# A change to a kernel

A Trainium2 kernel in raw Bass. Each change is traced through the code before it is run; then its result is given, and at the end why.

## The inputs

The reference program's inputs, by name, type and shape:

~~~text
x: float32 [2, 2048, 512]
itok_B_0_15: int32 [2]
itok_B_0_7: int32 [2]
L0_cond_down_W: float32 [128, 512]
L0_cond_down_b: float32 [128]
L0_cond_up_W: float32 [512, 128]
L0_cond_up_b: float32 [512]
L0_cond_expert_W: float32 [16, 128, 128]
L0_cond_expert_b: float32 [16, 128]
L0_cond_domain_emb: float32 [16, 128]
L0_cond_ln_gamma: float32 [512]
L0_cond_ln_beta: float32 [512]
L1_cond_Wi: float32 [8, 512, 2048]
L1_cond_bi: float32 [8, 2048]
L1_cond_Wo: float32 [8, 2048, 512]
L1_cond_bo: float32 [8, 512]
L1_cond_gamma: float32 [8, 512]
L1_cond_beta: float32 [8, 512]
~~~

## The kernel

This version passes the check below. Parts that the changes do not touch are left out, as marked.

~~~python
from contextlib import ExitStack
import concourse.bass as bass
from concourse import mybir
ALU = mybir.AluOpType
ACT = mybir.ActivationFunctionType
F32 = mybir.dt.float32
F32R = mybir.dt.float32r
I32 = mybir.dt.int32
P = 128
BATCH, SEQ, D = 2, 2048, 512
A = 128
FF = 2048
E0, E1 = 16, 8
EPS0, EPS1 = 1e-5, 1e-12
TOK = 512
SUB = TOK // P
HALF = TOK // 2
KD = D // P
CH = FF // P
BLK = 32
TILES = BATCH * SEQ // TOK
PER_BATCH = SEQ // TOK
WI_AHEAD, WO_AHEAD = 4, 2
WI_RING, WO_RING, H_RING = 4, 4, 4
UP_AT, NORM_AT, TURN_AT, SPLIT_AT = (4, 6, 8, 10), (5, 7, 9, 11), (6, 8, 10, 12), (7, 9, 11, 13)
WARM = (4, 2)
EARLY = 4
LATE = 6
def adapter_ffn(nc, xT_d, x_d, ids_d, down_d, upW_d, exp_d, vec0_d, w_d, bi_d, vec1_d, out_d):
    with ExitStack() as ctx:
        def sb(name, shape, dt=F32):
            return ctx.enter_context(nc.sbuf_tensor(name, shape, dt))
        def sem(name):
            return ctx.enter_context(nc.semaphore(name))
        w_raw = sb("w_raw", [P, CH, 2, D])
        wi = sb("wi", [P, WI_RING, 2, KD, P], F32R)
        wo = sb("wo", [P, WO_RING, 2, D], F32R)
        x1t = [sb(f"x1t{i}", [P, 2, KD, TOK], F32R) for i in range(2)]
        rows = sb("rows", [P, 2, SUB, D])
        h = sb("h", [P, H_RING, 2, TOK], F32R)
        xt_raw = sb("xt_raw", [P, KD, TOK])
        xt = sb("xt", [P, 2, 2, TOK], F32R)
        hid = sb("hid", [P, 2, TOK], F32R)
        down_w = sb("down_w", [P, 2, KD, A], F32R)
        up_w = sb("up_w", [P, 2, D], F32R)
        exp_t = w_raw[:, CH - 1, 0, 0:A]
# ... lines 47 to 49 left out
        bi_now = sb("bi_now", [P, 2, CH])
        down_raw = sb("down_raw", [P, D])
        up_raw = rows[:, 1, 0, :]
        exp_raw = sb("exp_raw", [P, BATCH, 2 * A + 3])
        down_b = exp_raw[:, 0, A:A + 1]
        exp_off = [fold_w[:, b, 1, 0:A] for b in range(BATCH)]
        ident = sb("ident", [P, P])
        up_b = sb("up_b", [P, BATCH, D])
        vec0 = sb("vec0", [P, 2, D])
        g0, be0 = vec0[:, 0, :], vec0[:, 1, :]
        vec1 = sb("vec1", [P, BATCH, 3, D])
        bi = sb("bi", [P, BATCH, CH])
        hid_b = sb("hid_b", [P, BATCH])
        flags = sb("flags", [1, 2 * BATCH])
        ones = rows[:, 1, 1, 0:P]
        up_b_raw = rows[:, 1, 3, :]
        fold_copy = [rows[:, 1, 1 + b, :] for b in range(BATCH)]
        valid = sb("valid", [P, 3, BATCH])
        ids = sb("ids", [1, 4, BATCH], I32)
        idx = sb("idx", [1, 2, BATCH], I32)
        warm = sb("warm", [P, 1])
        neghalf = sb("neghalf", [P, 1])
        stats = [sb(f"stats{i}", [P, SUB, 6]) for i in range(2)]
        mv = [sb(f"mv{i}", [P, SUB, 2]) for i in range(2)]
        var = [sb(f"var{i}", [P, SUB]) for i in range(2)]
        rstd = [sb(f"rstd{i}", [P, SUB]) for i in range(2)]
        ps_h = ctx.enter_context(nc.psum_tensor("ps_h", [P, 2, TOK], F32))
        acc = ctx.enter_context(nc.psum_tensor("acc", [P, SUB, D], F32))
        ps0 = ctx.enter_context(nc.psum_tensor("ps0", [P, 2, TOK], F32))
        def xt_part(u, k):
            return xt[:, k % 2, :, :]
        def fold_bank(b):
            return ps0[:, 0, :] if b else ps_h[:, 1, :]
        def first_gelu(s):
            return w_raw[:, CH - 1, 1, s * P:(s + 1) * P]
        def first_expert(s):
            return w_raw[:, CH - 2, 0, s * P:(s + 1) * P]
        def half(j):
            return slice(j // 2 * HALF, (j // 2 + 1) * HALF)
        def pair(j):
            return slice(j % 2 * 2, j % 2 * 2 + 2)
        def h_slot(t, c):
            return x1t[0][:, :, c - CH + 2, :] if t == TILES - 1 and c >= CH - 2 else h[:, c % H_RING, :, :]
        def wo_slot(t, c):
            return x1t[0][:, :, c - CH + KD, :] if t == TILES - 1 and c >= CH - 2 else wo[:, c % WO_RING, :, :]
        def hidden_bank(t, c):
            return acc[:, c - 2, :] if isinstance(t, int) and t == 0 and c in (2, 3) else ps_h[:, c % 2, :]
        ids_landed = sem("ids_landed")
        exp_hi, exp_off_ready, act_step = sem("exp_hi"), sem("exp_off_ready"), sem("act_step")
        ones_ready, exp_t_ready, hid_b_ready = sem("ones_ready"), sem("exp_t_ready"), sem("hid_b_ready")
        hid_first, mid_done, mid_ready = sem("hid_first"), sem("mid_done"), sem("mid_ready")
        valid_ready = sem("valid_ready")
        flags_ready, flags_spread = sem("flags_ready"), sem("flags_spread")
        down_landed, up_landed, up_b_landed = sem("down_landed"), sem("up_landed"), sem("up_b_landed")
        bias_copied = sem("bias_copied")
        fold_copied = sem("fold_copied")
        exp_landed = [sem(f"exp_landed{b}") for b in range(BATCH)]
        fold_exp_landed = sem("fold_exp_landed")
        gamma_landed, beta_landed = sem("gamma_landed"), sem("beta_landed")
        wi_first = [sem(f"wi_first{c}") for c in range(EARLY)]
        bi_landed = [sem(f"bi_landed{b}") for b in range(BATCH)]
        ffn_landed = [sem(f"ffn_landed{b}") for b in range(BATCH)]
        xt_first = [sem(f"xt_first{k}") for k in range(KD)]
# ... lines 113 to 130 left out
        down_done = sem("down_done")
# ... lines 132 to 144 left out
        res_ready = sem("res_ready")
        def wait(eng, s, value):
            if not isinstance(value, int) or value > 0:
                eng.wait_ge(s, value)
        def ahead(t, bt, bu, c):
            return (t, bt, c) if c < CH else (t + 1, bu, c - CH)
        def for_tiles(tile):
            for t in range(TILES):
                tile(t, t % 2, t // PER_BATCH, (t + 1) // PER_BATCH if t + 1 < TILES else None)
        block = ctx.enter_context(nc.Block())
        @block.sync
        def _(sp):
            sp.dma_start(ids[:, 0:2, :], ids_d.rearrange("p (i b) -> p i b", b=BATCH)).then_inc(ids_landed, 16)
            sp.wait_ge(idx_ready, 1)
            e0 = [sp.value_load(idx[0:1, 0, b:b + 1], min_val=0, max_val=E0 - 1) for b in range(1)]
            sp.dma_start(exp_raw[:, 0, 0:A + 3], exp_d[e0[0], :, 0:A + 3]).then_inc(exp_landed[0], 16)
            sp.dma_start(up_b_raw, vec0_d[:, 0, :]).then_inc(up_b_landed, 16)
            sp.dma_start(up_raw, upW_d).then_inc(up_landed, 16)
            def first_xt(j):
                sp.dma_start(xt_raw[:, pair(j), half(j)], xT_d[0, :, pair(j), half(j)]).then_inc(xt_first[j], 16)
            def first_rows(s):
                sp.dma_start(rows[:, 0, s, :], x_d[0, s, :, :]).then_inc(rows_landed[s], 16)
            first_rows(0)
            first_rows(1)
            sp.dma_start(vec0[:, 0, :], vec0_d[:, 1, :]).then_inc(gamma_landed, 16)
            first_xt(2)
            first_xt(3)
            sp.dma_start(vec0[:, 1, :], vec0_d[:, 2, :]).then_inc(beta_landed, 16)
            sp.dma_start(exp_raw[:, 0, A + 3:], exp_d[e0[0], :, A + 3:]).then_inc(fold_exp_landed, 16)
            first_rows(2)
            first_rows(3)
            sp.wait_ge(idx_ready, 2)
            e1 = [sp.value_load(idx[0:1, 1, b:b + 1], min_val=0, max_val=E1 - 1) for b in range(BATCH)]
            def load_w(b, c):
                sp.dma_start(w_raw[:, c, :, :], w_d[e1[b], c, :, :, :]).then_inc(w_landed[c], 16)
            def load_ffn(b):
                sp.dma_start(vec1[:, b, :, :], vec1_d[e1[b], :, :, :].to_broadcast([P, 3, D])).then_inc(ffn_landed[b], 16)
            for c in range(EARLY):
                sp.dma_start(w_raw[:, c, 0, :], w_d[e1[0], c, :, 0, :]).then_inc(wi_first[c], 16)
            e01 = sp.value_load(idx[0:1, 0, 1:2], min_val=0, max_val=E0 - 1)
            sp.dma_start(exp_raw[:, 1, A + 1:], exp_d[e01, :, A + 1:]).then_inc(exp_landed[1], 16)
            for b in range(BATCH):
                sp.dma_start(bi[:, b, :], bi_d[e1[b], :, :]).then_inc(bi_landed[b], 16)
            for c in (0, 1):
                sp.dma_start(w_raw[:, c, 1, :], w_d[e1[0], c, :, 1, :]).then_inc(w_landed[c], 16)
            sp.wait_ge(down_done, KD)
            sp.dma_start(xt_raw[:, :, :], xT_d[1, :, :, :]).then_inc(xt_landed, 16)
            for c in range(2, EARLY):
                sp.dma_start(w_raw[:, c, 1, :], w_d[e1[0], c, :, 1, :]).then_inc(w_landed[c], 16)
            for c in range(EARLY, 8):
                load_w(0, c)
# ... lines 196 to 202 left out
            sp.wait_ge(up_w_ready, 1)
            sp.wait_ge(valid_ready, 1)
            sp.wait_ge(fold_done, 2)
            sp.wait_ge(up_b_ready, 2)
            sp.wait_ge(fold_split, 2)
            for s in range(SUB):
                sp.wait_ge(xb_ready, s + 1)
                sp.dma_start(rows[:, 1, s, :], x_d[1, s, :, :]).then_inc(rows_landed[s], 16)
            load_ffn(1)
            def load_xt(u):
                sp.wait_ge(xt_split, KD * (u - 1))
                sp.dma_start(xt_raw[:, :, :], xT_d[u, :, :, :]).then_inc(xt_landed, 16)
            def store_y(t, s, parity):
                sp.wait_ge(y_ready, SUB * t + s + 1)
                sp.dma_start(out_d[t, s, :, :], rows[:, parity, s, :]).then_inc(y_stored[s], 16)
            def load_rows(u, s, parity):
                sp.wait_ge(y_stored[s], 16 * (u - 1))
                sp.dma_start(rows[:, parity, s, :], x_d[u, s, :, :]).then_inc(rows_landed[s], 16)
            def turn(t, parity, xt_too):
                if xt_too:
                    load_xt(t + 2)
                store_y(t - 1, 0, 1 - parity)
                for s in range(1, SUB):
                    store_y(t - 1, s, 1 - parity)
                    load_rows(t + 1, s - 1, 1 - parity)
                load_rows(t + 1, SUB - 1, 1 - parity)
# ... lines 229 to 240 left out
            for s in range(SUB):
                sp.wait_ge(y_stored[s], 16 * TILES)
        @block.gpsimd
        def _(pool):
# ... lines 245 to 249 left out
            def wi_rest(t, c):
                pool.wait_ge(wi_hi, CH * t + c + 1)
                slot = wi[:, c % WI_RING, :, :, :]
                pool.tensor_tensor(slot[:, 1], w_raw[:, c, 0, :].rearrange("p (k i) -> p k i", k=KD),
                                   slot[:, 0].bitcast(F32), ALU.subtract).then_inc(wi_lo, 1)
            def wo_rest(t, c):
                pool.wait_ge(wo_hi, CH * t + c + 1)
                slot = wo_slot(t, c)
                pool.tensor_tensor(slot[:, 1], w_raw[:, c, 1, :], slot[:, 0].bitcast(F32),
                                   ALU.subtract).then_inc(wo_lo, 1)
            def inverse_root(blk, t, s):
                pool.wait_ge(var_ready[blk], SUB * t + s + 1)
                pool.tensor_tensor(rstd[blk][:, s:s + 1], var[blk][:, s:s + 1], neghalf[:, :],
                                   ALU.pow).then_inc(rstd_ready[blk], 1)
            def add_up_bias(u, bu, s, parity):
                pool.wait_ge(rows_landed[s], 16 * (u + 1))
                pool.sem_inc(rows_seen, 1)
                r = rows[:, parity, s, :]
                pool.tensor_tensor(r, r, up_b[:, bu, :], ALU.add).then_inc(xb_ready, 1)
            def add_out_bias(u, bu, s, parity):
                pool.wait_ge(turned, SUB * u + s + 1)
                pool.sem_inc(turned_seen, 1)
                r = rows[:, parity, s, :]
                pool.tensor_tensor(r, r, vec1[:, bu, 0, :], ALU.add).then_inc(res_ready, 1)
            pool.wait_ge(valid_ready, 1)
            pool.wait_ge(const_ready, 3)
            for b in range(BATCH):
                pool.tensor_scalar(exp_off[b], ident[:, :], valid[:, 1, b:b + 1], None, ALU.mult).then_inc(exp_off_ready, 1)
            def add_raw_bias(s):
                pool.wait_ge(rows_landed[s], 16)
                pool.sem_inc(rows_seen, 1)
                pool.wait_ge(xb_ready, s)
                r = rows[:, 0, s, :]
                pool.tensor_tensor(r, r, up_b_raw, ALU.add).then_inc(xb_ready, 1)
            def up_bias(b):
                pool.wait_ge(bias_copied, b + 1)
                pool.tensor_tensor(up_b[:, b, :], up_b[:, b, :], up_b_raw, ALU.add).then_inc(up_b_ready, 1)
            def expert_weights(b):
                pool.wait_ge(exp_hi, b + 1)
                pool.wait_ge(exp_off_ready, b + 1)
                pool.tensor_tensor(exp_w[b], exp_w[b], exp_off[b].bitcast(F32),
                                   ALU.add).then_inc(exp_w_ready, 1)
            def fold_rest(b):
                pool.wait_ge(fold_copied, b + 1)
                pool.tensor_tensor(fold_w[:, b, 1, :], fold_copy[b], fold_w[:, b, 0, :].bitcast(F32),
                                   ALU.subtract).then_inc(fold_split, 1)
            pool.wait_ge(up_b_landed, 16)
            add_raw_bias(1)
            inverse_root(0, 0, 0)
            add_raw_bias(2)
            expert_weights(0)
            inverse_root(0, 0, 1)
            wi_rest(0, 0)
            wi_rest(0, 1)
            add_raw_bias(3)
            expert_weights(1)
            wi_rest(0, 2)
            inverse_root(0, 0, 2)
            wi_rest(0, 3)
            inverse_root(0, 0, 3)
            wo_rest(0, 0)
            wo_rest(0, 1)
            up_bias(0)
            fold_rest(0)
            fold_rest(1)
            pool.wait_ge(ffn_landed[0], 16)
            def tile(t, parity, bt, bu):
                more = bu is not None
                for c in range(CH):
# ... lines 319 to 327 left out
                    if more and c in NORM_AT:
                        inverse_root(0, t + 1, NORM_AT.index(c))
                    if more or c + WO_AHEAD < CH:
                        wo_rest(*ahead(t, bt, bu, c + WO_AHEAD)[::2])
# ... lines 332 to 337 left out
                        pool.wait_ge(ffn_landed[1], 16)
            for_tiles(tile)
            t = TILES - 1
            for s in range(SUB):
                inverse_root(1, t, s)
        @block.scalar
        def _(act):
            act.dma_start(down_raw[:, :], down_d).then_inc(down_landed, 16)
            for j in (0, 1):
                act.dma_start(xt_raw[:, pair(j), half(j)], xT_d[0, :, pair(j), half(j)]).then_inc(xt_first[j], 16)
            act.wait_ge(const_ready, 2)
            act.activation(warm[:, :], neghalf[:, :], ACT.Gelu)
            def xt_round(u, k):
                act.wait_ge(xt_landed, 16 * u)
                act.wait_ge(down_done, KD * u + k - 1)
                act.activation(xt_part(u, k)[:, 0], xt_raw[:, k, :], ACT.Copy).then_inc(xt_hi, 1)
            def hidden_bias(b):
                act.wait_ge(valid_ready, 1)
                act.wait_ge(exp_landed[b], 16)
                act.activation(hid_b[:, b:b + 1], exp_raw[:, b, A + 1:A + 2], ACT.Identity, scale=valid[:, 0, b:b + 1],
                               bias=exp_raw[:, b, A + 2:A + 3]).then_inc(hid_b_ready, 1)
            def first_hidden(s):
                act.wait_ge(down_done, s // 2 * 2 + 2)
                act.activation(first_gelu(s), ps0[:, s // 2, s * P:(s + 1) * P], ACT.Gelu,
                               bias=down_b).then_inc(hid_first, 1)
            def first_mid(s):
                act.wait_ge(hid_b_ready, 1)
                act.wait_ge(mid_done, s + 1)
                act.activation(first_expert(s), ps_h[:, s % 2, 0:P], ACT.Identity,
                               bias=hid_b[:, 0:1]).then_inc(mid_ready, 1)
            def hidden(u):
                act.wait_ge(down_done, KD * (u + 1))
                act.activation(hid[:, 0, :], ps0[:, 0, :], ACT.Gelu, bias=down_b)
                act.activation(ps0[:, 0, :], ps0[:, 0, :], ACT.Gelu, bias=down_b).then_inc(hid_hi, 1)
            def fold_round(b):
                act.wait_ge(fold_done, b + 1)
                act.activation(fold_w[:, b, 0, :], fold_bank(b), ACT.Copy).then_inc(fold_hi, 1)
                act.activation(fold_copy[b], fold_bank(b), ACT.Copy).then_inc(fold_copied, 1)
            def x1t_round(u, s, parity):
                act.wait_ge(turned, SUB * u + s + 1)
                act.activation(x1t[parity][:, 0, :, s * P:(s + 1) * P],
                               ps0[:, s % 2, :].rearrange("p (k i) -> p k i", k=KD), ACT.Copy).then_inc(x1t_hi, 1)
            def wi_round(t, bt, c):
                if isinstance(t, int) and t == 0 and c < EARLY:
                    act.wait_ge(wi_first[c], 16)
                else:
                    act.wait_ge(w_landed[c], 16 * (bt + 1))
                wait(act, mm1_done, CH * t + c - WI_RING + 1)
                act.activation(wi[:, c % WI_RING, 0, :, :],
                               w_raw[:, c, 0, :].rearrange("p (k i) -> p k i", k=KD), ACT.Copy).then_inc(wi_hi, 1)
            def wo_round(t, bt, c):
                act.wait_ge(w_landed[c], 16 * (bt + 1))
                if t == TILES - 1 and c >= CH - 2:
                    act.wait_ge(mm1_done, CH * t)
                else:
                    wait(act, mm2_done, SUB * (CH * t + c - WO_RING + 1))
                act.activation(wo_slot(t, c)[:, 0, :], w_raw[:, c, 1, :], ACT.Copy).then_inc(wo_hi, 1)
            def gelu(t, c, parity):
                first = isinstance(t, int) and t == 0
                if c == 0 and first:
                    act.wait_ge(bi_landed[0], 16)
                elif c == 0:
                    act.wait_ge(bi_now_ready, t)
                act.wait_ge(mm1_done, CH * t + c + 1)
                bias = bi[:, 0, c:c + 1] if first else bi_now[:, parity, c:c + 1]
                bank = hidden_bank(t, c)
                act.activation(h_slot(t, c)[:, 0, :], bank, ACT.Gelu, bias=bias)
                act.activation(bank, bank, ACT.Gelu, bias=bias).then_inc(gelu_done, 1)
            def expert_scale(b, landed):
                act.wait_ge(valid_ready, 1)
                act.wait_ge(landed, 16)
                act.activation(exp_w[b], exp_raw[:, b, A + 3:], ACT.Identity,
                               scale=valid[:, 0, b:b + 1]).then_inc(exp_hi, 1)
            def expert_bias(b):
                wait(act, bias_done, b)
                act.wait_ge(hid_b_ready, b + 1)
                act.activation(exp_b[:, 0, :], hid_b[:, b:b + 1].to_broadcast([P, P]), ACT.Copy).then_inc(act_step, 1)
                act.wait_ge(act_step, b + 1)
                act.activation(exp_b[:, 1, :], exp_b[:, 0, :].bitcast(F32), ACT.Identity, scale=-1.0,
                               bias=hid_b[:, b:b + 1]).then_inc(exp_b_ready, 1)
            def copy_bias(b, bank):
                act.wait_ge(bias_done, b + 1)
                act.activation(up_b[:, b, :], bank, ACT.Copy).then_inc(bias_copied, 1)
            hidden_bias(0)
            first_hidden(0)
            first_hidden(1)
            first_mid(0)
            first_mid(1)
            expert_bias(0)
            first_hidden(2)
            first_hidden(3)
            first_mid(2)
            first_mid(3)
            expert_scale(0, fold_exp_landed)
            x1t_round(0, 0, 0)
            wi_round(0, 0, 0)
            wi_round(0, 0, 1)
            wi_round(0, 0, 2)
            x1t_round(0, 1, 0)
            fold_round(0)
            wi_round(0, 0, 3)
            hidden_bias(1)
            expert_scale(1, exp_landed[1])
            fold_round(1)
            copy_bias(0, ps0[:, 1, :])
            expert_bias(1)
            for c in range(WO_AHEAD):
                wo_round(0, 0, c)
            x1t_round(0, 2, 0)
            x1t_round(0, 3, 0)
            xt_round(1, 0)
            xt_round(1, 1)
            for c in range(EARLY):
                gelu(0, c, 0)
            copy_bias(1, ps0[:, 1, :])
            def tile(t, parity, bt, bu):
                more = bu is not None
                for c in range(CH):
                    if more and c in SPLIT_AT:
                        x1t_round(t + 1, SPLIT_AT.index(c), 1 - parity)
                    if more and c in (0, 1) and not (isinstance(t, int) and t == 0 and c == 0):
                        xt_round(t + 1, 2 * c)
# ... lines 460 to 472 left out
            for_tiles(tile)
        @block.vector
        def _(dve):
            steps = [0]
            def step(ins):
                steps[0] += 1
                ins.then_inc(setup_step, 1)
                dve.wait_ge(setup_step, steps[0])
            dve.memset(ones, 1.0).then_inc(ones_ready, 1)
            dve.wait_ge(ids_landed, 16)
            dve.tensor_scalar(idx[:, 0, :], ids[:, 0, :], 0.0, float(E0 - 1), ALU.max, ALU.min).then_inc(idx_ready, 1)
            step(dve.tensor_scalar(ids[:, 2, :], ids[:, 1, :], 0.0, float(E1), ALU.is_lt, ALU.mult))
            step(dve.tensor_tensor(ids[:, 3, :], ids[:, 1, :], ids[:, 2, :], ALU.add))
            dve.tensor_scalar(idx[:, 1, :], ids[:, 3, :], 0.0, float(E1 - 1), ALU.max, ALU.min).then_inc(idx_ready, 1)
            is_valid, is_not = flags[:, 0:BATCH], flags[:, BATCH:2 * BATCH]
            step(dve.tensor_scalar(is_valid, ids[:, 0, :], 0.0, None, ALU.is_ge))
            step(dve.tensor_scalar(is_not, ids[:, 0, :], float(E0), None, ALU.is_lt))
            step(dve.tensor_tensor(is_valid, is_valid, is_not, ALU.mult))
            dve.tensor_scalar(is_not, is_valid, -1.0, 1.0, ALU.mult, ALU.add).then_inc(flags_ready, 1)
            def split(dst_hi, dst_lo, src):
                step(dve.tensor_copy(dst_hi, src))
                step(dve.tensor_tensor(dst_lo, src, dst_hi.bitcast(F32), ALU.subtract))
            def chunks(a, n=KD):
                return a.rearrange("p (k i) -> p k i", k=n)
            def xt_rest(u, k):
                dve.wait_ge(xt_hi, KD * (u - 1) + k + 1)
                part = xt_part(u, k)
                dve.tensor_tensor(part[:, 1], xt_raw[:, k, :], part[:, 0].bitcast(F32),
                                  ALU.subtract).then_inc(xt_split, 1)
            def hid_rest(u):
                dve.wait_ge(hid_hi, u)
                dve.tensor_tensor(hid[:, 1, :], ps0[:, 0, :], hid[:, 0, :].bitcast(F32),
                                  ALU.subtract).then_inc(hid_split, 1)
            def normalize(blk, t, subs, part, row, gamma, beta, eps, done):
# ... lines 507 to 525 left out
            def adapter_sum(u, s, parity, bank):
                r = rows[:, parity, s, :]
                dve.wait_ge(up_done, SUB * u + s + 1)
                dve.wait_ge(xb_ready, SUB * u + s + 1)
                dve.tensor_tensor(bank, bank, r, ALU.add).then_inc(sum_ready[0], 1)
            def adapter_rows(u, subs, parity, bank):
                normalize(0, u, subs, bank, lambda s: rows[:, parity, s, :], g0, be0, EPS0, x1_ready)
            def turn_blocks(u, s, parity):
                dve.wait_ge(x1_ready, SUB * u + s + 1)
                for q in range(P // BLK):
                    for g in range(P // BLK):
                        src = chunks(rows[q * BLK:(q + 1) * BLK, parity, s, :])[:, :, g * BLK:(g + 1) * BLK]
                        dst = chunks(ps0[g * BLK:(g + 1) * BLK, s % 2, :])[:, :, q * BLK:(q + 1) * BLK]
                        last = dve.transpose(dst, src)
                last.then_inc(turned, 1)
            def x1t_rest(u, s, parity):
                dve.wait_ge(x1t_hi, SUB * u + s + 1)
                part = x1t[parity][:, :, :, s * P:(s + 1) * P]
                dve.tensor_tensor(part[:, 1], chunks(ps0[:, s % 2, :]), part[:, 0].bitcast(F32),
                                  ALU.subtract).then_inc(x1t_split, 1)
            def h_rest(t, c):
                dve.wait_ge(gelu_done, CH * t + c + 1)
                dve.tensor_tensor(h_slot(t, c)[:, 1, :], hidden_bank(t, c), h_slot(t, c)[:, 0, :].bitcast(F32),
                                  ALU.subtract).then_inc(h_split, 1)
            def take_acc(t, s, parity):
                if isinstance(t, int) and t == TILES - 1:
                    dve.wait_ge(mm2_done, SUB * (CH * t + CH - LATE) + (s + 1) * LATE + (s == 0))
                else:
                    dve.wait_ge(mm2_done, SUB * (CH * t + CH - 1) + s + 1)
                dve.wait_ge(res_ready, SUB * t + s + 1)
                r = rows[:, parity, s, :]
                to = acc[:, s, :] if isinstance(t, int) and t == TILES - 1 else r
                dve.tensor_tensor(to, acc[:, s, :], r, ALU.add).then_inc(sum_ready[1], 1)
            def out_rows(t, bt, subs, parity):
                row = lambda s: rows[:, parity, s, :]
                normalize(1, t, subs, row, row, vec1[:, bt, 1, :], vec1[:, bt, 2, :],
                          EPS1, y_ready)
            def last_stats(s):
                t = TILES - 1
                dve.wait_ge(sum_ready[1], SUB * t + s + 1)
                dve.bn_stats(stats[1][:, s, :], acc[:, s, :]).then_inc(stats_ready[1], 1)
                dve.wait_ge(stats_ready[1], SUB * t + s + 1)
                dve.bn_aggr(mv[1][:, s, :], stats[1][:, s, :]).then_inc(mv_ready[1], 1)
                dve.wait_ge(mv_ready[1], SUB * t + s + 1)
                dve.tensor_scalar(var[1][:, s:s + 1], mv[1][:, s, 1:2], EPS1, None, ALU.add).then_inc(var_ready[1], 1)
            def last_center(s):
                dve.scalar_tensor_tensor(out=acc[:, s, :], in0=acc[:, s, :], scalar=mv[1][:, s, 0:1],
                                         in1=vec1[:, BATCH - 1, 1, :], op0=ALU.subtract,
                                         op1=ALU.mult).then_inc(centered[1], 1)
            def last_scale(s):
                t = TILES - 1
                dve.wait_ge(centered[1], SUB * t + s + 1)
                dve.wait_ge(rstd_ready[1], SUB * t + s + 1)
                dve.scalar_tensor_tensor(out=rows[:, 1, s, :], in0=acc[:, s, :], scalar=rstd[1][:, s:s + 1],
                                         in1=vec1[:, BATCH - 1, 2, :], op0=ALU.mult, op1=ALU.add).then_inc(y_ready, 1)
            dve.wait_ge(down_landed, 16)
            step(dve.tensor_copy(down_w[:, 0, :, :], chunks(down_raw[:, :])))
            dve.tensor_tensor(down_w[:, 1, :, :], chunks(down_raw[:, :]), down_w[:, 0, :, :].bitcast(F32),
                              ALU.subtract).then_inc(down_w_ready, 1)
            dve.wait_ge(flags_spread, 1)
            dve.tensor_copy(valid[:, 0:2, :], ps0[:, 1, 0:2 * BATCH].rearrange("p (i b) -> p i b", b=BATCH)).then_inc(valid_ready, 1)
            dve.wait_ge(exp_landed[0], 16)
            dve.wait_ge(exp_off_ready, 1)
            dve.wait_ge(valid_ready, 1)
            dve.scalar_tensor_tensor(out=exp_t, in0=exp_raw[:, 0, 0:A], scalar=valid[:, 0, 0:1],
                                     in1=exp_off[0].bitcast(F32), op0=ALU.mult, op1=ALU.add).then_inc(exp_t_ready, 1)
            dve.wait_ge(up_landed, 16)
            step(dve.tensor_copy(up_w[:, 0, :], up_raw))
            dve.tensor_tensor(up_w[:, 1, :], up_raw, up_w[:, 0, :].bitcast(F32), ALU.subtract).then_inc(up_w_ready, 1)
            dve.wait_ge(up_b_landed, 16)
            dve.wait_ge(rows_landed[0], 16)
            dve.sem_inc(rows_seen, 1)
            dve.tensor_tensor(rows[:, 0, 0, :], rows[:, 0, 0, :], up_b_raw, ALU.add).then_inc(xb_ready, 1)
            def acc_part(s):
                return acc[:, s, :]
            def first_stats(s):
                dve.wait_ge(sum_ready[0], s + 1)
                dve.bn_stats(stats[0][:, s, :], acc[:, s, :]).then_inc(stats_ready[0], 1)
            def first_var(s):
                dve.wait_ge(stats_ready[0], s + 1)
                dve.bn_aggr(mv[0][:, s, :], stats[0][:, s, :]).then_inc(mv_ready[0], 1)
                dve.wait_ge(mv_ready[0], s + 1)
                dve.tensor_scalar(var[0][:, s:s + 1], mv[0][:, s, 1:2], EPS0, None, ALU.add).then_inc(var_ready[0], 1)
            def first_center(s):
                dve.scalar_tensor_tensor(out=acc[:, s, :], in0=acc[:, s, :], scalar=mv[0][:, s, 0:1], in1=g0,
                                         op0=ALU.subtract, op1=ALU.mult).then_inc(centered[0], 1)
            def first_scale(s):
                dve.wait_ge(centered[0], s + 1)
                dve.wait_ge(rstd_ready[0], s + 1)
                dve.scalar_tensor_tensor(out=rows[:, 0, s, :], in0=acc[:, s, :], scalar=rstd[0][:, s:s + 1], in1=be0,
                                         op0=ALU.mult, op1=ALU.add).then_inc(x1_ready, 1)
# ... lines 617 to 621 left out
            adapter_sum(0, 1, 0, acc_part(1))
            dve.wait_ge(beta_landed, 16)
            first_scale(0)
            first_stats(1)
# ... lines 626 to 683 left out
        def _(pe):
            def three(out, left, right, start, stop):
                pe.matmul(out, left[0], right[0], start=start, stop=False)
                pe.matmul(out, left[0], right[1], start=False, stop=False)
                return pe.matmul(out, left[1], right[0], start=False, stop=stop)
            def up_products(bank, c, parity, a, b):
                for k in range(KD):
                    last = three(bank[:, a:b], [wi[:, c % WI_RING, i, k, :] for i in (0, 1)],
                                 [x1t[parity][:, i, k, a:b] for i in (0, 1)], k == 0, k == KD - 1)
                return last
            def up_layer(t, c, parity):
                n = CH * t + c
                pe.wait_ge(wi_lo, n + 1)
                if c == 0:
                    pe.wait_ge(x1t_split, SUB * (t + 1))
                wait(pe, h_split, n - 1)
                up_products(ps_h[:, c % 2, :], c, parity, 0, TOK).then_inc(mm1_done, 1)
            def down_product(t, c, s):
                three(acc[:, s, :], [h_slot(t, c)[:, i, s * P:(s + 1) * P] for i in (0, 1)],
                      [wo_slot(t, c)[:, i, :] for i in (0, 1)], c == 0, c == CH - 1).then_inc(mm2_done, 1)
            def down_layer(t, c):
                n = CH * t + c
                pe.wait_ge(wo_lo, n + 1)
                pe.wait_ge(h_split, n + 1)
                first = isinstance(t, int) and t == 0 and c == 0
                for s in (2, 3, 0, 1) if first else range(SUB):
                    if first and s < 2:
                        pe.wait_ge(h_split, s + 3)
                    elif c == 0:
                        wait(pe, sum_ready[1], SUB * (t - 1) + s + 1)
                    down_product(t, c, s)
            def adapter_down(u, k):
                pe.wait_ge(xt_split, KD * (u - 1) + k + 1)
                if k == 0:
                    pe.wait_ge(x1t_split, SUB * u - 1)
                three(ps0[:, 0, :], [down_w[:, i, k, :] for i in (0, 1)], [xt_part(u, k)[:, i] for i in (0, 1)],
                      k == 0, k == KD - 1).then_inc(down_done, 1)
            def first_down(j):
                if j == 0:
                    pe.wait_ge(down_landed, 16)
                pe.wait_ge(xt_first[j], 16)
                for k in (j % 2 * 2, j % 2 * 2 + 1):
                    last = pe.matmul(ps0[:, j // 2, half(j)], down_raw[:, k * A:(k + 1) * A], xt_raw[:, k, half(j)],
                                     start=k == 0, stop=k == KD - 1)
                last.then_inc(down_done, 1)
            def first_mid(s):
                pe.wait_ge(exp_t_ready, 1)
                pe.wait_ge(hid_first, s + 1)
                wait(pe, mid_ready, s - 1)
                pe.matmul(ps_h[:, s % 2, 0:P], exp_t, first_gelu(s), start=True, stop=True).then_inc(mid_done, 1)
            def first_up(s):
                pe.wait_ge(up_landed, 16)
                pe.wait_ge(mid_ready, s + 1)
                pe.matmul(acc[:, s, :], first_expert(s), up_raw, start=True, stop=True).then_inc(up_done, 1)
            def fold_product(b):
                pe.wait_ge(exp_w_ready, b + 1)
                pe.wait_ge(up_landed, 16)
                pe.matmul(fold_bank(b), exp_w[b], up_raw, start=True, stop=True).then_inc(fold_done, 1)
            def bias_product(b, bank):
                pe.wait_ge(exp_b_ready, b + 1)
                pe.wait_ge(up_w_ready, 1)
                three(bank, [exp_b[:, i, :] for i in (0, 1)], [up_w[:, i, :] for i in (0, 1)],
                      True, True).then_inc(bias_done, 1)
            def first_early(s):
                bank, at = ps_h[:, 0, :], slice((s - 1) * P, (s + 1) * P)
                pe.wait_ge(wi_lo, 1)
                pe.wait_ge(x1t_hi, s + 1)
                for k in range(KD):
                    for i in (0, 1):
                        pe.matmul(bank[:, at], wi[:, 0, i, k, :], x1t[0][:, 0, k, at], start=k + i == 0, stop=False)
                pe.wait_ge(x1t_split, s + 1)
                for k in range(KD):
                    last = pe.matmul(bank[:, at], wi[:, 0, 0, k, :], x1t[0][:, 1, k, at], start=False, stop=k == KD - 1)
                return last
            def adapter_up(u, bu, s, bank):
                pe.wait_ge(hid_split, u)
                three(bank, [hid[:, i, s * P:(s + 1) * P] for i in (0, 1)],
                      [fold_w[:, bu, i, :] for i in (0, 1)], True, True).then_inc(up_done, 1)
            def turn(s):
                pe.wait_ge(x1_ready, s + 1)
                for k in range(KD):
                    last = pe.transpose(ps0[:, s % 2, k * P:(k + 1) * P], rows[:, 0, s, k * P:(k + 1) * P], ident[:, :])
                last.then_inc(turned, 1)
            def keep_warm(n, bank):
                for _ in range(n):
                    pe.matmul(bank[:, 0:P], ones, ones, start=True, stop=True)
            def early_products(c, s):
                pe.wait_ge(wi_lo, c + 1)
                return up_products(hidden_bank(0, c), c, 0, (s - 1) * P, (s + 1) * P)
            pe.wait_ge(ones_ready, 1)
            keep_warm(WARM[0], ps_h[:, 1, :])
            pe.wait_ge(flags_ready, 1)
            pe.matmul(ps0[:, 1, 0:2 * BATCH], ones[0:1, :], flags[:, :], start=True, stop=True).then_inc(flags_spread, 1)
            keep_warm(WARM[1], ps_h[:, 1, :])
            pe.wait_ge(const_ready, 3)
            first_down(0)
            first_down(1)
            first_mid(0)
            first_mid(1)
            first_up(0)
            first_up(1)
            pe.wait_ge(valid_ready, 1)
            first_down(2)
            first_down(3)
            first_mid(2)
            first_mid(3)
            turn(0)
            first_up(2)
            pe.wait_ge(mid_ready, SUB)
            fold_product(0)
            turn(1)
            first_up(3)
            first_early(1)
            pe.wait_ge(fold_copied, 1)
            early_products(1, 1)
            fold_product(1)
            bias_product(0, ps0[:, 1, :])
            early_products(2, 1)
            pe.wait_ge(fold_copied, 2)
# ... lines 803 to 847 left out
def kernel(x, itok_B_0_15, itok_B_0_7, L0_cond_down_W, L0_cond_down_b, L0_cond_up_W, L0_cond_up_b,
           L0_cond_expert_W, L0_cond_expert_b, L0_cond_domain_emb, L0_cond_ln_gamma, L0_cond_ln_beta,
           L1_cond_Wi, L1_cond_bi, L1_cond_Wo, L1_cond_bo, L1_cond_gamma, L1_cond_beta):
    import numpy as np
    import concourse.bacc as bacc
    from concourse.bass_utils import run_bass_kernel_spmd
    x = np.asarray(x)
    wi = np.asarray(L1_cond_Wi).reshape(E1, KD, P, CH, P).transpose(0, 3, 2, 1, 4).reshape(E1, CH, P, 1, D)
    wo = np.asarray(L1_cond_Wo).reshape(E1, CH, P, 1, D)
    arrays = {
        "xT": x.reshape(TILES, TOK, KD, P).transpose(0, 3, 2, 1),
        "x": x.reshape(TILES, SUB, P, D),
        "ids": np.concatenate([np.asarray(itok_B_0_15), np.asarray(itok_B_0_7)]).reshape(1, 2 * BATCH),
        "down": np.asarray(L0_cond_down_W).reshape(A, KD, P).transpose(2, 1, 0).reshape(P, KD * A),
        "up_w": np.asarray(L0_cond_up_W).T,
        "exp": np.concatenate([np.asarray(L0_cond_expert_W).transpose(0, 2, 1),
                               np.broadcast_to(np.asarray(L0_cond_down_b).reshape(1, A, 1), (E0, A, 1)),
                               np.asarray(L0_cond_expert_b).reshape(E0, A, 1),
                               np.asarray(L0_cond_domain_emb).reshape(E0, A, 1),
                               np.asarray(L0_cond_expert_W)], axis=2),
        "vec0": np.broadcast_to(np.stack([np.asarray(L0_cond_up_b), np.asarray(L0_cond_ln_gamma),
                                          np.asarray(L0_cond_ln_beta)]).reshape(1, 3, D), (P, 3, D)),
        "w": np.concatenate([wi, wo], axis=3),
        "bi": np.asarray(L1_cond_bi).reshape(E1, CH, P).transpose(0, 2, 1),
        "vec1": np.stack([np.asarray(L1_cond_bo), np.asarray(L1_cond_gamma),
                          np.asarray(L1_cond_beta)], axis=1).reshape(E1, 1, 3, D),
    }
    nc = bacc.Bacc("TRN2", target_bir_lowering=False, num_devices=1, dynamic_dma_scratch_size=1024)
    ins, args = {}, []
    for name, a in arrays.items():
        a = np.ascontiguousarray(a)
        ins[f"in_{name}"] = a
        args.append(nc.dram_tensor(f"in_{name}", a.shape, mybir.dt.from_np(a.dtype), kind="ExternalInput").ap())
    args.append(nc.dram_tensor("out", (TILES, SUB, P, D), F32, kind="ExternalOutput").ap())
# ... lines 882 to 885 left out
~~~

## The check

Each version is built for the chip and then run in the instruction-level simulator with its race detector on. The run must end, and the outputs must be finite and agree with the reference within bounds. A version can fail by a data race, a semaphore race, a deadlock, NaN or inf, wrong values, a read of memory that it has not written, or a refusal by the build. The simulator fills memory that was never written with NaN and refuses most reads of bytes that still belong to an earlier tile.

## Change 1, to the kernel above

~~~diff
--- before.py
+++ after.py
@@ -23,10 +23,10 @@
 WI_AHEAD, WO_AHEAD = 4, 2
 WI_RING, WO_RING, H_RING = 4, 4, 4
 UP_AT, NORM_AT, TURN_AT, SPLIT_AT = (4, 6, 8, 10), (5, 7, 9, 11), (6, 8, 10, 12), (7, 9, 11, 13)
-WARM = (4, 2)
+WARM = (5, 2)
 EARLY = 4
 LATE = 6
-def adapter_ffn(nc, xT_d, x_d, ids_d, down_d, upW_d, exp_d, vec0_d, w_d, bi_d, vec1_d, out_d):
+def adapter_ffn(nc, xT0_d, xT_d, x_d, ids_d, down_d, upW_d, exp_d, vec0_d, w_d, bi_d, vec1_d, out_d):
     with ExitStack() as ctx:
         def sb(name, shape, dt=F32):
             return ctx.enter_context(nc.sbuf_tensor(name, shape, dt))
@@ -60,11 +60,11 @@
         vec1 = sb("vec1", [P, BATCH, 3, D])
         bi = sb("bi", [P, BATCH, CH])
         hid_b = sb("hid_b", [P, BATCH])
-        flags = sb("flags", [1, 2 * BATCH])
         ones = rows[:, 1, 1, 0:P]
         up_b_raw = rows[:, 1, 3, :]
         fold_copy = [rows[:, 1, 1 + b, :] for b in range(BATCH)]
-        valid = sb("valid", [P, 3, BATCH])
+        flags = sb("flags", [P, 2 * BATCH])
+        valid = sb("valid", [P, 2, BATCH])
         ids = sb("ids", [1, 4, BATCH], I32)
         idx = sb("idx", [1, 2, BATCH], I32)
         warm = sb("warm", [P, 1])
@@ -84,10 +84,10 @@
             return w_raw[:, CH - 1, 1, s * P:(s + 1) * P]
         def first_expert(s):
             return w_raw[:, CH - 2, 0, s * P:(s + 1) * P]
-        def half(j):
-            return slice(j // 2 * HALF, (j // 2 + 1) * HALF)
-        def pair(j):
-            return slice(j % 2 * 2, j % 2 * 2 + 2)
+        def first_part(s):
+            return xt_raw.rearrange("p k t -> p (k t)")[:, s * D:(s + 1) * D]
+        def first_bank(s):
+            return ps0[:, s % 2, s * P:(s + 1) * P]
         def h_slot(t, c):
             return x1t[0][:, :, c - CH + 2, :] if t == TILES - 1 and c >= CH - 2 else h[:, c % H_RING, :, :]
         def wo_slot(t, c):
@@ -158,18 +158,16 @@
             sp.wait_ge(idx_ready, 1)
             e0 = [sp.value_load(idx[0:1, 0, b:b + 1], min_val=0, max_val=E0 - 1) for b in range(1)]
             sp.dma_start(exp_raw[:, 0, 0:A + 3], exp_d[e0[0], :, 0:A + 3]).then_inc(exp_landed[0], 16)
-            sp.dma_start(up_b_raw, vec0_d[:, 0, :]).then_inc(up_b_landed, 16)
-            sp.dma_start(up_raw, upW_d).then_inc(up_landed, 16)
-            def first_xt(j):
-                sp.dma_start(xt_raw[:, pair(j), half(j)], xT_d[0, :, pair(j), half(j)]).then_inc(xt_first[j], 16)
+            def first_xt(s):
+                sp.dma_start(first_part(s), xT0_d[s, :, :]).then_inc(xt_first[s], 16)
             def first_rows(s):
                 sp.dma_start(rows[:, 0, s, :], x_d[0, s, :, :]).then_inc(rows_landed[s], 16)
             first_rows(0)
             first_rows(1)
             sp.dma_start(vec0[:, 0, :], vec0_d[:, 1, :]).then_inc(gamma_landed, 16)
             first_xt(2)
+            sp.dma_start(vec0[:, 1, :], vec0_d[:, 2, :]).then_inc(beta_landed, 16)
             first_xt(3)
-            sp.dma_start(vec0[:, 1, :], vec0_d[:, 2, :]).then_inc(beta_landed, 16)
             sp.dma_start(exp_raw[:, 0, A + 3:], exp_d[e0[0], :, A + 3:]).then_inc(fold_exp_landed, 16)
             first_rows(2)
             first_rows(3)
@@ -179,10 +177,10 @@
                 sp.dma_start(w_raw[:, c, :, :], w_d[e1[b], c, :, :, :]).then_inc(w_landed[c], 16)
             def load_ffn(b):
                 sp.dma_start(vec1[:, b, :, :], vec1_d[e1[b], :, :, :].to_broadcast([P, 3, D])).then_inc(ffn_landed[b], 16)
+            e01 = sp.value_load(idx[0:1, 0, 1:2], min_val=0, max_val=E0 - 1)
+            sp.dma_start(exp_raw[:, 1, A + 1:], exp_d[e01, :, A + 1:]).then_inc(exp_landed[1], 16)
             for c in range(EARLY):
                 sp.dma_start(w_raw[:, c, 0, :], w_d[e1[0], c, :, 0, :]).then_inc(wi_first[c], 16)
-            e01 = sp.value_load(idx[0:1, 0, 1:2], min_val=0, max_val=E0 - 1)
-            sp.dma_start(exp_raw[:, 1, A + 1:], exp_d[e01, :, A + 1:]).then_inc(exp_landed[1], 16)
             for b in range(BATCH):
                 sp.dma_start(bi[:, b, :], bi_d[e1[b], :, :]).then_inc(bi_landed[b], 16)
             for c in (0, 1):
@@ -297,14 +295,14 @@
             add_raw_bias(1)
             inverse_root(0, 0, 0)
             add_raw_bias(2)
+            inverse_root(0, 0, 1)
             expert_weights(0)
-            inverse_root(0, 0, 1)
             wi_rest(0, 0)
+            expert_weights(1)
             wi_rest(0, 1)
             add_raw_bias(3)
-            expert_weights(1)
+            inverse_root(0, 0, 2)
             wi_rest(0, 2)
-            inverse_root(0, 0, 2)
             wi_rest(0, 3)
             inverse_root(0, 0, 3)
             wo_rest(0, 0)
@@ -344,7 +342,9 @@
         def _(act):
             act.dma_start(down_raw[:, :], down_d).then_inc(down_landed, 16)
             for j in (0, 1):
-                act.dma_start(xt_raw[:, pair(j), half(j)], xT_d[0, :, pair(j), half(j)]).then_inc(xt_first[j], 16)
+                act.dma_start(first_part(j), xT0_d[j, :, :]).then_inc(xt_first[j], 16)
+            act.dma_start(up_raw, upW_d).then_inc(up_landed, 16)
+            act.dma_start(up_b_raw, vec0_d[:, 0, :]).then_inc(up_b_landed, 16)
             act.wait_ge(const_ready, 2)
             act.activation(warm[:, :], neghalf[:, :], ACT.Gelu)
             def xt_round(u, k):
@@ -357,8 +357,8 @@
                 act.activation(hid_b[:, b:b + 1], exp_raw[:, b, A + 1:A + 2], ACT.Identity, scale=valid[:, 0, b:b + 1],
                                bias=exp_raw[:, b, A + 2:A + 3]).then_inc(hid_b_ready, 1)
             def first_hidden(s):
-                act.wait_ge(down_done, s // 2 * 2 + 2)
-                act.activation(first_gelu(s), ps0[:, s // 2, s * P:(s + 1) * P], ACT.Gelu,
+                act.wait_ge(down_done, s + 1)
+                act.activation(first_gelu(s), first_bank(s), ACT.Gelu,
                                bias=down_b).then_inc(hid_first, 1)
             def first_mid(s):
                 act.wait_ge(hid_b_ready, 1)
@@ -420,8 +420,8 @@
                 act.activation(up_b[:, b, :], bank, ACT.Copy).then_inc(bias_copied, 1)
             hidden_bias(0)
             first_hidden(0)
+            first_mid(0)
             first_hidden(1)
-            first_mid(0)
             first_mid(1)
             expert_bias(0)
             first_hidden(2)
@@ -431,13 +431,13 @@
             expert_scale(0, fold_exp_landed)
             x1t_round(0, 0, 0)
             wi_round(0, 0, 0)
+            hidden_bias(1)
+            expert_scale(1, exp_landed[1])
             wi_round(0, 0, 1)
+            x1t_round(0, 1, 0)
             wi_round(0, 0, 2)
-            x1t_round(0, 1, 0)
             fold_round(0)
             wi_round(0, 0, 3)
-            hidden_bias(1)
-            expert_scale(1, exp_landed[1])
             fold_round(1)
             copy_bias(0, ps0[:, 1, :])
             expert_bias(1)
@@ -479,12 +479,13 @@
                 ins.then_inc(setup_step, 1)
                 dve.wait_ge(setup_step, steps[0])
             dve.memset(ones, 1.0).then_inc(ones_ready, 1)
+            step(dve.memset(flags[:, :], 0.0))
             dve.wait_ge(ids_landed, 16)
             dve.tensor_scalar(idx[:, 0, :], ids[:, 0, :], 0.0, float(E0 - 1), ALU.max, ALU.min).then_inc(idx_ready, 1)
             step(dve.tensor_scalar(ids[:, 2, :], ids[:, 1, :], 0.0, float(E1), ALU.is_lt, ALU.mult))
             step(dve.tensor_tensor(ids[:, 3, :], ids[:, 1, :], ids[:, 2, :], ALU.add))
             dve.tensor_scalar(idx[:, 1, :], ids[:, 3, :], 0.0, float(E1 - 1), ALU.max, ALU.min).then_inc(idx_ready, 1)
-            is_valid, is_not = flags[:, 0:BATCH], flags[:, BATCH:2 * BATCH]
+            is_valid, is_not = flags[0:1, 0:BATCH], flags[0:1, BATCH:2 * BATCH]
             step(dve.tensor_scalar(is_valid, ids[:, 0, :], 0.0, None, ALU.is_ge))
             step(dve.tensor_scalar(is_not, ids[:, 0, :], float(E0), None, ALU.is_lt))
             step(dve.tensor_tensor(is_valid, is_valid, is_not, ALU.mult))
@@ -583,7 +584,7 @@
             dve.tensor_tensor(down_w[:, 1, :, :], chunks(down_raw[:, :]), down_w[:, 0, :, :].bitcast(F32),
                               ALU.subtract).then_inc(down_w_ready, 1)
             dve.wait_ge(flags_spread, 1)
-            dve.tensor_copy(valid[:, 0:2, :], ps0[:, 1, 0:2 * BATCH].rearrange("p (i b) -> p i b", b=BATCH)).then_inc(valid_ready, 1)
+            dve.tensor_copy(valid[:, :, :], acc[:, 3, 0:2 * BATCH].rearrange("p (i b) -> p i b", b=BATCH)).then_inc(valid_ready, 1)
             dve.wait_ge(exp_landed[0], 16)
             dve.wait_ge(exp_off_ready, 1)
             dve.wait_ge(valid_ready, 1)
@@ -718,14 +719,16 @@
                     pe.wait_ge(x1t_split, SUB * u - 1)
                 three(ps0[:, 0, :], [down_w[:, i, k, :] for i in (0, 1)], [xt_part(u, k)[:, i] for i in (0, 1)],
                       k == 0, k == KD - 1).then_inc(down_done, 1)
-            def first_down(j):
-                if j == 0:
+            def first_down(s, ks=range(KD)):
+                if s == 0:
                     pe.wait_ge(down_landed, 16)
-                pe.wait_ge(xt_first[j], 16)
-                for k in (j % 2 * 2, j % 2 * 2 + 1):
-                    last = pe.matmul(ps0[:, j // 2, half(j)], down_raw[:, k * A:(k + 1) * A], xt_raw[:, k, half(j)],
+                pe.wait_ge(xt_first[s], 16)
+                wait(pe, hid_first, s - 1)
+                for k in ks:
+                    down = pe.matmul(first_bank(s), down_raw[:, k * A:(k + 1) * A], first_part(s)[:, k * P:(k + 1) * P],
                                      start=k == 0, stop=k == KD - 1)
-                last.then_inc(down_done, 1)
+                if k == KD - 1:
+                    down.then_inc(down_done, 1)
             def first_mid(s):
                 pe.wait_ge(exp_t_ready, 1)
                 pe.wait_ge(hid_first, s + 1)
@@ -773,16 +776,16 @@
             pe.wait_ge(ones_ready, 1)
             keep_warm(WARM[0], ps_h[:, 1, :])
             pe.wait_ge(flags_ready, 1)
-            pe.matmul(ps0[:, 1, 0:2 * BATCH], ones[0:1, :], flags[:, :], start=True, stop=True).then_inc(flags_spread, 1)
+            pe.matmul(acc[:, 3, 0:2 * BATCH], ones, flags[:, :], start=True, stop=True).then_inc(flags_spread, 1)
             keep_warm(WARM[1], ps_h[:, 1, :])
             pe.wait_ge(const_ready, 3)
             first_down(0)
-            first_down(1)
+            first_down(1, (0, 1))
             first_mid(0)
+            first_down(1, (2, 3))
+            first_up(0)
             first_mid(1)
-            first_up(0)
             first_up(1)
-            pe.wait_ge(valid_ready, 1)
             first_down(2)
             first_down(3)
             first_mid(2)
@@ -855,6 +858,7 @@
     wi = np.asarray(L1_cond_Wi).reshape(E1, KD, P, CH, P).transpose(0, 3, 2, 1, 4).reshape(E1, CH, P, 1, D)
     wo = np.asarray(L1_cond_Wo).reshape(E1, CH, P, 1, D)
     arrays = {
+        "xT0": x.reshape(TILES, SUB, P, KD, P)[0].transpose(0, 3, 2, 1).reshape(SUB, P, D),
         "xT": x.reshape(TILES, TOK, KD, P).transpose(0, 3, 2, 1),
         "x": x.reshape(TILES, SUB, P, D),
         "ids": np.concatenate([np.asarray(itok_B_0_15), np.asarray(itok_B_0_7)]).reshape(1, 2 * BATCH),
~~~

### Trace

1. Hunks in order.
- `WARM` (4,2) becomes (5,2); new argument `xT0_d`.
- `flags` becomes [P,4]; `valid` becomes [P,2,BATCH].
- `half`/`pair` give way to `first_part(s)` (flat xt_raw columns s*512..) and `first_bank(s)` = `ps0[:, s%2, s*128:(s+1)*128]`.
- SP: the `up_b_raw` and `up_raw` loads go; `first_xt` reads `xT0_d`; beta moves before `first_xt(3)`.
- SP: the `exp_raw[:,1,…]` load moves before the `wi_first` loads.
- Pool: reorders `inverse_root`, `expert_weights`, `wi_rest`.
- ACT: issues the xT0 parts 0, 1 and the two up loads.
- ACT `first_hidden`: waits `down_done >= s+1`, reads `first_bank(s)`.
- ACT: `first_mid(0)` before `first_hidden(1)`.
- ACT: `hidden_bias(1)`, `expert_scale(1)`, `x1t_round(0,1,0)` move earlier.
- DVE: memset of `flags`; flag operations on partition 0.
- DVE: `valid` copied from `acc[:,3,0:4]`.
- PE `first_down(s, ks)`: new wait `hid_first >= s-1`.
- PE: flags matmul into `acc[:,3]` with K=128; `first_down(1)` split around `first_mid(0)`; `pe.wait_ge(valid_ready, 1)` removed.
- Host: array `xT0` second... placed first in `arrays`.

2. Layout. `x.reshape(TILES,SUB,P,KD,P)[0]` has axes (s, token, k, feature); `transpose(0,3,2,1)` gives (s, feature, k, token), reshaped to [4,128,512]. `first_part(s)[:, k*128:(k+1)*128]` is then feature chunk k on partitions by 128 tokens of block s, matching `down_raw[:, k*A:(k+1)*A]`. `xT0` is first in the dict and `xT0_d` is first after `nc`. The four parts cover columns 0..2047 of xt_raw exactly once.

3. `down_done` count. One increment per s, only when the last k is 3: the call with ks (0,1) adds none, so the total is 4, as before. The reload of `xt_raw` waits `down_done >= KD`, after every first-tile read.

4. PSUM banks in ps0. s=0 and 2 use bank ps0[:,0], s=1 and 3 use ps0[:,1]. Can `first_down(2)` write bank 0 while ACT `first_hidden(0)` reads it? `wait(pe, hid_first, 1)` blocks it; `first_down(3)` waits `hid_first >= 2`. `turn(0)` writes ps0[:,0] after `first_mid(3)` has waited `hid_first >= 4`. In the split group, `first_mid(0)` with start=True lands in ps_h[:,0]. The Trainium skill, "PSUM — Partial Sum Buffer", says the first-matmul flag clears bits only in the bank holding the output, so the open group in ps0[:,1] keeps accumulating.

5. Flags. The memset is wrapped in `step`, so it completes before the partition-0 writes; `flags_ready` follows those. `ones.T @ flags` over 128 rows sums row 0 and zeros, giving the same flags. Operands are F32 SBUF [128,128] and [128,4], output PSUM. The printed uses of `valid` are rows 0 and 1 only. `flags` grows by nothing per partition.

6. Removed `valid_ready` wait on PE. It guarded ps0[:,1], which DVE no longer reads there. The new hazard is `first_up(3)` writing acc[:,3] against the DVE copy. `first_mid(0)` waits `exp_t_ready`, raised by a DVE instruction that sits behind `dve.wait_ge(valid_ready, 1)`. Every `first_up` comes later on PE, so the read of acc[:,3] is finished first.

7. `down_b` = `exp_raw[:,0,A:A+1]`: `hidden_bias(0)` precedes `first_hidden(0)` on ACT and waits `exp_landed[0]`. The moved up loads write rows[:,1,0] and rows[:,1,3], apart from `ones` in rows[:,1,1]; readers still wait `up_landed`, `up_b_landed`.

8. Early cycles. ACT `first_mid(0)` needs `mid_done >= 1`; PE `first_mid(0)` needs `hid_first >= 1` and `exp_t_ready`, neither behind it. ACT `first_hidden(1)` needs `down_done >= 2`, from `first_down(1,(2,3))`, which precedes `first_up(0)`. PE `first_mid(1)` needs `hid_first >= 2`, met. `first_mid(2)` needs `mid_ready >= 1`. `expert_bias(0)` needs `hid_b_ready` and `act_step`, which its own first activation raises. The chain runs through.

9. Later cycles. Pool `expert_weights(0)` needs `exp_hi >= 1`, from ACT after `first_mid(3)`; PE reaches `first_mid(3)` before `turn(0)`. `inverse_root(0,0,1)` now precedes it, so `turn(1)` does not depend on it. `wi_rest(0,0)` needs ACT `wi_round(0,0,0)`, after `x1t_round(0,0,0)`, needing `turn(0)`. `expert_weights(1)` needs `expert_scale(1)`, now right after; it needs only `exp_landed[1]`. `x1t_round(0,1,0)` needs `turn(1)`, after `fold_product(0)`, needing `exp_w_ready >= 1`: available. `inverse_root(0,0,2)` now precedes `wi_rest(0,2)`; it needs DVE's `first_var(2)`, hence `first_up(2)` and `xb_ready >= 3`, both earlier. PE's `first_early(1)` needs `x1t_split >= 2` and `wi_lo >= 1`. The DVE order for s=2 is left out. A DVE wait on `mm1_done` before var 2 would close a cycle; in the earlier order var 2 already gated `wi_rest(0,3)`, needed for hidden chunk 3, and `x1_ready` for s=2 gates all chunk completions through `x1t_split`, so var 2 cannot wait on them.

10. Counted semaphores under the new order. `hid_b_ready`: `hidden_bias(1)` moves earlier, but stays after all four ACT `first_mid` and `expert_bias(0)`. Can its increment meet a wait for 1? Those waits are already passed when it issues. `exp_hi`: increments from `expert_scale(0)` then `(1)` on one ACT queue, which the Trainium skill, "PSUM — Partial Sum Buffer", gives as strict FIFO; waits for 1 and 2 keep their meaning. `exp_w_ready`, `wi_lo`, `rstd_ready[0]`, `xb_ready` keep the index order on Pool.

11. Data under the moved ACT work. `expert_scale(1)` writes `exp_w[1]` and `expert_weights(1)` reads `exp_off[1]` = `fold_w[:,1,1,0:A]`, later overwritten by `fold_rest(1)`, which follows `fold_copied >= 2`, after `fold_product(1)` waited `exp_w_ready >= 2`. The definition of `exp_w` is in the left-out lines 47 to 49, so an alias between `exp_w[0]` and `exp_w[1]` or other buffers is not visible. `hidden_bias(1)` writes column 1 of `hid_b`, while earlier readers use column 0. `x1t_round(0,1,0)` reads ps0[:,1] after `turned >= 2`; the later PE write there, `bias_product(0, ps0[:,1,:])`, follows `first_early(1)`, which waited `x1t_split >= 2`. `fold_product(1)` writes ps0[:,0] after the same wait covers `x1t_rest` for s=0.

12. `turn(1)` writes ps0[:,1] after `hid_first >= 4`, so `first_hidden(3)` has read it. `fold_product(0)` writes ps_h[:,1] after `mid_ready >= SUB`. The extra warm matmul touches only ps_h[:,1].

13. Weighing. No printed line gives a race, cycle or illegal operand. The riskiest new access is `first_down(2)` and `(3)` writing a bank that ACT has just read, closed by `wait(pe, hid_first, s - 1)`; next is acc[:,3], closed through `exp_t_ready`. Open risk lies in the unseen `exp_w` definition and the unseen DVE order. The forecast is a pass.

Verdict before the run: it passes the check (chance of passing: 77 in 100).

### Result

The version passed the check. It also gave the right result on a Trainium2 chip.

## Why change 1 passed

A near version failed with a data race:

~~~text
PsumBankConflict: PSUM bank conflict (core 0): PE WRITE(ps0) and the earlier DVE READ(ps0) both use PSUM bank 7, partitions 0-31, and nothing orders them: the earlier instruction is DVE instruction #13 and engine PE is only synchronized with DVE instructions through #10.
Prior Instruction I-2760 : DVE TensorCopy wait:S[flags_spread]>=1 out=[dt.float32@valid_set:[[4, 128], [1, 4]]] in=[dt.float32@ps0_set+512:[[1024, 128], [1, 4]]]  update:S[valid_ready]++1
[cut]
~~~

From that version to this one:

~~~diff
--- before.py
+++ after.py
@@ -585,5 +585,5 @@
                               ALU.subtract).then_inc(down_w_ready, 1)
             dve.wait_ge(flags_spread, 1)
-            dve.tensor_copy(valid[:, :, :], ps0[:, 1, 0:2 * BATCH].rearrange("p (i b) -> p i b", b=BATCH)).then_inc(valid_ready, 1)
+            dve.tensor_copy(valid[:, :, :], acc[:, 3, 0:2 * BATCH].rearrange("p (i b) -> p i b", b=BATCH)).then_inc(valid_ready, 1)
             dve.wait_ge(exp_landed[0], 16)
             dve.wait_ge(exp_off_ready, 1)
@@ -777,5 +777,5 @@
             keep_warm(WARM[0], ps_h[:, 1, :])
             pe.wait_ge(flags_ready, 1)
-            pe.matmul(ps0[:, 1, 0:2 * BATCH], ones, flags[:, :], start=True, stop=True).then_inc(flags_spread, 1)
+            pe.matmul(acc[:, 3, 0:2 * BATCH], ones, flags[:, :], start=True, stop=True).then_inc(flags_spread, 1)
             keep_warm(WARM[1], ps_h[:, 1, :])
             pe.wait_ge(const_ready, 3)
~~~

The weak place is where `first_down(1, (0, 1))` now stands, ahead of the `exp_t_ready` wait in `first_mid(0)`. In the earlier kernel `first_down(2)` was the first down-projection write into `ps0[:, 1]`, and both the `exp_t_ready` wait in `first_mid(0)` and `pe.wait_ge(valid_ready, 1)` stood before it and kept it behind the DVE copy of the flags.

Now `first_down(1, (0, 1))` writes `first_bank(1)`, columns 128:256 of `ps0[:, 1]`, much earlier. It waits only on `xt_first[1]`, since `wait(pe, hid_first, s - 1)` is skipped for s=1.

The near version kept the flags in `ps0[:, 1, 0:2 * BATCH]`. Its message names I-2760, the copy into `valid` (DVE #13). PE was synchronized only through #10, which by count is the `flags_ready` instruction. The PE write is not named. By the printed order it is a matmul of `first_down(1, (0, 1))`, the only PE write to that bank between the flags matmul and the `exp_t_ready` wait in `first_mid(0)`.

The rule comes from the message and from the Trainium skill, "PSUM — Partial Sum Buffer": two engines in one bank and quadrant collide even at disjoint columns. The near version on a chip: not run.

This version moves the flags to `acc[:, 3, 0:2 * BATCH]`. The next printed PE write there, `first_up(3)`, comes after `pe.wait_ge(exp_t_ready, 1)` in `first_mid(0)`. DVE raises that semaphore behind `dve.wait_ge(valid_ready, 1)`, so the copy has finished.

The trace in hindsight. Step 6 decided it: DVE no longer reads `ps0[:, 1]` there, and `exp_t_ready` orders `acc[:, 3]`.

Step 9 has three false phrases:
- "`turn(1)` does not depend on it": `fold_product(0)` precedes `turn(1)` on PE and waits `exp_w_ready >= 1`, which `expert_weights(0)` raises.
- "now right after": `hidden_bias(1)` stands between `wi_round(0, 0, 0)` and `expert_scale(1, …)`.
- "needs only `exp_landed[1]`": it also waits `valid_ready >= 1`.

None of these forms a cycle. Steps 9 and 11 rested on left-out lines (the DVE order, the `exp_w` definition). The pass shows no deadlock or race from either in the checked run.

To carry over. When a change removes a PE wait or moves a matmul earlier, list every other engine's earlier access to that PSUM bank, whatever its columns, and find the semaphore chain that orders it. Evaluate index-dependent waits such as `s - 1` for the trips where they are skipped.
